# A change to a kernel

A Trainium2 kernel in raw Bass. Each change is traced through the code before it is run; then its result is given, and at the end why.

## The inputs

From the reference program:

~~~python
kernel_name = 'mk_conv_attn_hybrid_d2_conv_nchw96_8a6215'
~~~

The reference program's inputs, by name, type and shape:

~~~text
x: float32 [16, 96, 64, 64]
L0_conv_in_proj_w: float32 [384, 96]
L0_conv_conv2d_w: float32 [192, 1, 3, 3]
L0_conv_m_in_proj_w: float32 [384, 192]
L0_conv_m_conv1d_w: float32 [192, 1, 3]
L0_conv_m_conv1d_b: float32 [192]
L0_conv_m_x_proj_w: float32 [44, 192]
L0_conv_m_dt_proj_w: float32 [192, 12]
L0_conv_m_dt_proj_b: float32 [192]
L0_conv_m_A_log: float32 [192, 16]
L0_conv_m_D: float32 [192]
L0_conv_m_out_proj_w: float32 [192, 192]
L0_conv_out_proj_w: float32 [96, 192]
L1_attn_w1: float32 [192, 96]
L1_attn_bn1_gamma: float32 [192]
L1_attn_bn1_beta: float32 [192]
L1_attn_bn1_mean: float32 [192]
L1_attn_bn1_var: float32 [192]
L1_attn_r: float32 [192, 192]
L1_attn_i: float32 [192, 192]
L1_attn_rb: float32 [192]
L1_attn_ib: float32 [192]
L1_attn_w2: float32 [96, 192]
L1_attn_bn2_gamma: float32 [96]
L1_attn_bn2_beta: float32 [96]
L1_attn_bn2_mean: float32 [96]
L1_attn_bn2_var: float32 [96]
L1_ffn_W1: float32 [384, 96]
L1_ffn_b1: float32 [384]
L1_ffn_W2: float32 [96, 384]
L1_ffn_b2: float32 [96]
~~~

## The kernel

This version passes the check below. Parts that the changes do not touch are left out, as marked.

~~~python
import concourse.bass as bass
from concourse import mybir
from contextlib import ExitStack
F32 = mybir.dt.float32
BF16 = mybir.dt.bfloat16
F16 = mybir.dt.float16
F8 = mybir.dt.float8e5
ALU = mybir.AluOpType
ACT = mybir.ActivationFunctionType
B, C, H, W = 16, 96, 64, 64
L = H * W
DI = 2 * C
# ... lines 13 to 20 left out
UN = 24
# ... lines 22 to 24 left out
        self.sem, self.names = sem, names.split()
    def after(self, run, name):
        return run * len(self.names) + (self.names.index(name) + 1)
def wait(eng, sem, value):
    if isinstance(value, int) and value <= 0:
        return
    eng.wait_ge(sem, value)
# ... lines 32 to 35 left out
def group_norm_stage(nc, x, group_mean, xn):
    CB = 512
    with ExitStack() as ctx:
        def sb(name, shape, dt=F32):
            return ctx.enter_context(nc.sbuf_tensor(name, shape, dt))
# ... lines 41 to 61 left out
        V = Steps(ctx.enter_context(nc.semaphore("gn_dve")), "stats mv gm dev vv rs norm")
# ... lines 63 to 72 left out
        def _(sp):
            sp.dma_start(gmat[:, :], group_mean).then_inc(s_const, 16)
            def load(g, b):
                wait_step(sp, V, g * 2 + (b - 2), "norm")
# ... lines 77 to 83 left out
        def _(dve):
            dve.wait_ge(s_zero, 2)
            def batch(g, b):
                r = g * 2 + b
                dve.wait_ge(s_load[b], g * 16 + 16)
                for k in range(L // CB):
                    last = nc.vector.bn_stats(stats[:, b, k, :], xg[:, b, k * CB:(k + 1) * CB])
                last.then_inc(V.sem, 1)
                wait_step(dve, V, r, "stats")
                stand_apart(dve, passed)
                nc.vector.bn_aggr(mv[:, b, :], stats[:, b, :, :]).then_inc(V.sem, 1)
                dve.wait_ge(pe_mean, r + 1)
                nc.vector.tensor_copy(gm[:, b, :], ps_m[:, 0:1]).then_inc(V.sem, 1)
                wait_step(dve, V, r, "gm")
                nc.vector.tensor_tensor(dev[:, b, :], mv[:, b, 0:1], gm[:, b, :], ALU.subtract).then_inc(V.sem, 1)
                wait_step(dve, V, r, "dev")
                nc.vector.scalar_tensor_tensor(vv[:, b, :], dev[:, b, :], dev[:, b, :], mv[:, b, 1:2],
                                               ALU.mult, ALU.add).then_inc(V.sem, 1)
                dve.wait_ge(act_sd, r + 1)
                nc.vector.reciprocal(rs[:, b, :], sd[:, b, :]).then_inc(V.sem, 1)
                wait_step(dve, V, r, "rs")
                wait(dve, s_store[b], g * (16 * NCH))
                nc.vector.tensor_scalar(padded[:, b, 1:H + 1, 1:W + 1],
                                        xg[:, b, :].rearrange("c (h w) -> c h w", h=H),
                                        gm[:, b, :], rs[:, b, :], ALU.subtract, ALU.mult).then_inc(V.sem, 1)
            pairs(dve, batch)
        @block.tensor
        def _(pe):
            pe.wait_ge(s_const, 16)
            def batch(g, b):
                r = g * 2 + b
                wait_step(pe, V, r, "mv")
                nc.tensor.matmul(ps_m[:, 0:1], gmat[:, :], mv[:, b, 0:1], start=True, stop=True).then_inc(pe_mean, 1)
                wait_step(pe, V, r, "vv")
# ... lines 118 to 120 left out
        def _(act):
            act.wait_ge(s_zero, 2)
            def batch(g, b):
# ... lines 124 to 126 left out
                wait_step(act, V, r, "norm")
# ... lines 128 to 134 left out
def scan_stage(nc, xn, w, delta):
    with ExitStack() as ctx:
        def sb(name, shape, dt=F32):
            return ctx.enter_context(nc.sbuf_tensor(name, shape, dt))
        def sem(name):
            return ctx.enter_context(nc.semaphore(name))
# ... lines 141 to 184 left out
        with nc.Block() as block:
# ... lines 186 to 197 left out
            def _(dve):
                dve.wait_ge(s_w, 15 * 16)
                for t in range(9):
                    nc.vector.tensor_tensor(taps[:, t, :, :], taps[:, t, :, :], win[:, :, :], ALU.mult)
# ... lines 202 to 226 left out
        PE = Steps(sem("pe_pre"), "xm0 xm1 xm2 xp dt0 dt1 dt2 z0 z1 z2 g0 g1 g2")
# ... lines 228 to 231 left out
        DV = Steps(sem("dve_pre"), "keep hist a0 b0 c0 a1 b1 c1 a2 b2 c2 xp m0 m1 m2")
# ... lines 233 to 250 left out
        with nc.Block() as block:
# ... lines 252 to 276 left out
            def _(pe):
# ... lines 278 to 280 left out
                def conv_product(par, n):
# ... lines 282 to 289 left out
                    last = n in (8, 17, 35)
                    ins = mm(out, taps[:, tap, group, :], win_[:, dy:dy + ROWS, dx:dx + W], first, last)
                    if last:
# ... lines 293 to 306 left out
                def body(r, par, t, k, conv, pre, S, post):
                    i1, q, nx = r + 1, r - 1, 1 - par
                    for s in range(UN):
                        U = r * UN + s
                        if S:
# ... lines 312 to 314 left out
                            wait(pe, u_ready, U)
# ... lines 316 to 318 left out
                            wait(pe, c_copied, U)
# ... lines 320 to 322 left out
                        if (S and s >= 2) or (post and s < 2):
                            late = s < 2
                            rr, pv, sv = (r - 1, 1 - par, s + UN - 2) if late else (r, par, s - 2)
                            tile, first, last = sv // 8, sv % 8 == 0, sv % 8 == 7
# ... lines 327 to 330 left out
                            wait(pe, ps_ready, U - 1)
                            mm(ps_y[:, (3 * pv + tile) % 2, :], ident[:, :], ps[:, sv % 2, :], first, last)\
# ... lines 333 to 411 left out
            def _(act):
# ... lines 413 to 416 left out
                def body(r, par, t, k, conv, pre, S, post):
                    i1, q, nx = r + 1, r - 1, 1 - par
                    for s in range(UN):
                        U = r * UN + s
                        if S:
# ... lines 422 to 424 left out
                            wait(act, h_ready, U - 1)
# ... lines 426 to 429 left out
                            wait(act, c_ready, U + 1)
                            wait(act, p_ready, U - 1)
# ... lines 432 to 501 left out
            def _(dve):
                def keep_states(U, sv, pv):
                    wait(dve, h_ready, U + 1)
                    nc.vector.tensor_scalar(hst[:, 2 * sv:2 * sv + 2], h[:, sv % 2, :, TC - 1], keepcol[:, 1 - pv, :],
                                            None, ALU.mult).then_inc(hst_kept, 1)
                def body(r, par, t, k, conv, pre, S, post):
                    i1, q, nx = r + 1, r - 1, 1 - par
                    for s in range(UN):
                        U = r * UN + s
                        if pre and s == 0:
# ... lines 512 to 514 left out
                            wait_step(dve, DV, i1 - 1, "c2")
                            nc.vector.tensor_scalar(xh[:, :, 0:2], xh[:, :, TC:TC + 2], keepcol[:, nx, :], None, ALU.mult)\
                              .then_inc(DV.sem, 1)
                        if S:
# ... lines 519 to 521 left out
                            wait(dve, b_ready, U + 1)
                            dtx_b = dtx[:, par, tile:tile + 1, :].to_broadcast([128, 2, TC])
                            nc.vector.tensor_tensor(u[:, s % 2, :, :], ps_b[:, :, :], dtx_b, ALU.mult).then_inc(u_ready, 1)
                            wait(dve, da_ready, U + 1)
                            wait(dve, p_ready, U - 1)
                            wait(dve, u_ready, U + 1)
                            wait(dve, hst_kept, U - (UN - 1))
                            for j in range(2):
                                ins = nc.vector.tensor_tensor_scan(
                                    h[:, s % 2, j, :], da[:, s % 2, j, :], u[:, s % 2, j, :],
                                    hst[:, 2 * s + j:2 * s + j + 1], ALU.mult, ALU.add)
                            ins.then_inc(h_ready, 1)
                            if s >= 1 and pre:
                                keep_states(U - 1, s - 1, par)
                        if s == 0 and S and not (isinstance(r, int) and r == 0):
                            keep_states(U - 1, UN - 1, 1 - par)
                        for tile, at, mine in ((0, 10, S), (1, 18, S), (2, 1, post)):
                            if s == at and mine:
                                rr, pv = (r, par) if tile < 2 else (r - 1, 1 - par)
                                wait(dve, y_summed, rr * UN + 8 * (tile + 1))
                                nc.vector.scalar_tensor_tensor(
                                    xs[:, pv, tile, :], xs[:, pv, tile, :], cols[:, tile, 4:5],
                                    ps_y[:, (3 * pv + tile) % 2, :], ALU.mult, ALU.add).then_inc(y_out, 1)
                        if post:
                            for n in {4: (0,), 5: (1, 2)}.get(s, ()):
                                wait_step(dve, PEQ, q, f"mo{n}")
                                nc.vector.tensor_tensor(gs[:, nx, n, :], (bank_b, bank_a, bank_b)[n], gs[:, nx, n, :],
                                                        ALU.mult).then_inc(DVQ.sem, 1)
                        if pre:
                            if s in (2, 3, 4):
# ... lines 552 to 556 left out
                                nc.vector.tensor_scalar(o, xh[:, n, 2:TC + 2], cols[:, n, 2:3], None, ALU.mult)\
                                  .then_inc(DV.sem, 1)
                                wait_step(dve, DV, i1, f"a{n}")
                                nc.vector.scalar_tensor_tensor(o, xh[:, n, 1:TC + 1], cols[:, n, 1:2], o,
                                                               ALU.mult, ALU.add).then_inc(DV.sem, 1)
                                wait_step(dve, DV, i1, f"b{n}")
                                nc.vector.scalar_tensor_tensor(o, xh[:, n, 0:TC], cols[:, n, 0:1], o,
                                                               ALU.mult, ALU.add).then_inc(DV.sem, 1)
# ... lines 565 to 570 left out
                            if s == 11:
                                wait(dve, u_ready, UN * (i1 - 1))
                                for n in T:
                                    wait_step(dve, AC, i1, f"ex{n}")
                                    nc.vector.tensor_scalar(dtx[:, nx, n, :], ab[:, n, :], 1.0, 1.0, ALU.add, ALU.subtract)\
                                      .then_inc(DV.sem, 1)
                        for n, at, mine in ((0, 19, pre), (1, 6, S), (2, 9, S)):
                            if s == at and mine:
                                of, pv = (i1, nx) if n == 0 else (r, par)
                                wait_step(dve, PO, of, f"d{n}")
                                nc.vector.tensor_tensor(dtx[:, pv, n, :], dt_[:, pv, n, :], xs[:, pv, n, :], ALU.mult)\
# ... lines 582 to 585 left out
            def _(pool):
# ... lines 587 to 589 left out
                def body(r, par, t, k, conv, pre, S, post):
                    i1, q, nx = r + 1, r - 1, 1 - par
                    for s in range(UN):
                        U = r * UN + s
                        if S:
                            wait(pool, h_ready, U + 1)
                            wait(pool, c_copied, U + 1)
                            wait(pool, ps_ready, U)
                            tt(p[:, :, :], h[:, s % 2, :, :], cc[:, s % 2, :, :], ALU.mult).then_inc(p_ready, 1)
                            wait(pool, p_ready, U + 1)
                            wait(pool, y_summed, U - 1)
                            tt(ps[:, s % 2, :], p[:, 0, :], p[:, 1, :], ALU.add).then_inc(ps_ready, 1)
                        for tile, at, mine in ((0, 10, S), (1, 18, S), (2, 1, post)):
                            if s == at and mine:
# ... lines 604 to 606 left out
                                tt(zs[:, pv, tile, :], xs[:, pv, tile, :], zs[:, pv, tile, :], ALU.mult)\
                                    .then_inc(yz_ready, 1)
                        if pre:
                            if s == 8:
                                wait_step(pool, AC, i1, "hi")
                                tt(rest[:, :], xp[0:64, :], parts[:, 0, :], ALU.subtract).then_inc(PO.sem, 1)
                            if s == 11:
                                wait_step(pool, AC, i1, "mid")
                                tt(rest[:, :], rest[:, :], parts[:, 1, :], ALU.subtract).then_inc(PO.sem, 1)
                            if s in E_AT:
                                n = E_AT.index(s)
                                wait_step(pool, DV, i1, f"m{n}")
                                tt(dtx[:, nx, n, :], ab[:, n, :], dtx[:, nx, n, :], ALU.subtract).then_inc(PO.sem, 1)
                        for n, at, mine in ((0, 15, pre), (1, 2, S), (2, 5, S)):
# ... lines 621 to 623 left out
                            if s == at:
                                wait_step(pool, AC, of, f"ln{n}")
                                wait_step(pool, PO, of, f"e{n}")
                                tt(lg[:, n, :], lg[:, n, :], dtx[:, pv, n, :], ALU.add).then_inc(PO.sem, 1)
                            if s == at + 1:
                                wait_step(pool, PO, of, f"l{n}")
                                tt(dt_[:, pv, n, :], dt_[:, pv, n, :], lg[:, n, :], ALU.add).then_inc(PO.sem, 1)
# ... lines 631 to 635 left out
def chunk_steps(eng, step, steps_after):
    for i in range(2 * NCH):
        step(0, i)
    with eng.Fori(1, G - 1) as g:
        for i in range(2 * NCH):
            step(g, i)
    for i in range(2 * NCH + steps_after):
        step(G - 1, i)
# ... lines 644 to 648 left out
def spectrum_in_stage(nc, x, delta, w, spec):
    NJ = NF // NCH
    with ExitStack() as ctx:
        def sb(name, shape, dt=F32):
            return ctx.enter_context(nc.sbuf_tensor(name, shape, dt))
        def sem(name):
            return ctx.enter_context(nc.semaphore(name))
        def pb(name, shape):
            return ctx.enter_context(nc.psum_tensor(name, shape, F32))
# ... lines 658 to 712 left out
        def _(pool):
# ... lines 714 to 716 left out
            def step(g, i):
                at = chunk_behind(g, i, 0)
                if at:
# ... lines 720 to 727 left out
                    nc.gpsimd.tensor_tensor(ts[:, k % 2, :].rearrange("c (a n) -> c a n", a=NJ), tokens, change, ALU.add)\
                      .then_inc(added, 1)
            chunk_steps(pool, step, 0)
        @block.vector
        def _(dve):
# ... lines 733 to 735 left out
            nc.vector.tensor_tensor(bn[:, 0, :], bn[:, 0, :], bn[:, 3, :], ALU.mult).then_inc(s_set, 1)
            dve.wait_ge(s_set, 5)
            nc.vector.tensor_tensor(w1[0:C, :], w1[0:C, :], bn[0:C, 0, :], ALU.mult).then_inc(s_set, 1)
            nc.vector.tensor_tensor(bn[:, 2, :], bn[:, 2, :], bn[:, 0, :], ALU.mult).then_inc(s_set, 1)
            dve.wait_ge(s_set, 7)
            nc.vector.tensor_tensor(w1[C:C + 1, :], bn[C:C + 1, 1, :], bn[C:C + 1, 2, :], ALU.subtract).then_inc(s_set, 1)
            def step(g, i):
                at = chunk_behind(g, i, 4)
                if at:
# ... lines 745 to 748 left out
                    nc.vector.tensor_tensor(tp[0:C, k % 2, :], tn[:, k % 4, :], lv[:, k % 4, :], ALU.mult)\
# ... lines 750 to 766 left out
            chunk_steps(dve, step, 6)
        @block.scalar
        def _(act):
            act.wait_ge(s_w, 5 * 16)
            act.wait_ge(s_set, 2)
            nc.scalar.activation(bn[:, 3, :], bn[:, 3, :], ACT.Sqrt, bias=eps[:, :]).then_inc(s_set, 1)
            def step(g, i):
                at = chunk_behind(g, i, 2)
                if at:
                    c, k, r = at
                    wait(act, copied, c + 1)
                    wait(act, varred, c - 1)
                    nc.scalar.activation(sq[:, k % 2, :], tn[:, k % 4, :], ACT.Square).then_inc(squared, 1)
                at = chunk_behind(g, i, 5)
                if at:
                    c, k, r = at
                    wait(act, four, (c - 1) * 2)
                    for hf in range(2):
                        wait(act, hid, c * 2 + (hf + 1))
                        nc.scalar.activation(h0[:, k % 2, hf, :, :],
                                             ps_h[:, hf, 0:2 * DI].rearrange("p (a c) -> p a c", a=2), ACT.Relu)\
                          .then_inc(relued, 1)
                at = chunk_behind(g, i, 2)
                if at:
                    c, k, r = at
                    wait(act, varred, c + 1)
                    wait(act, normed, c - 3)
                    nc.scalar.activation(lv[:, k % 4, :], ps_v[:, k % 2, :], ACT.Ln, bias=eps[0:C, :]).then_inc(logged, 1)
                    if k % 2 == 1:
                        wait(act, logged, c + 1)
                        pair = lv[:, k % 4 - 1:k % 4 + 1, :]
                        nc.scalar.activation(pair, pair, ACT.Exp, scale=-0.5).then_inc(exped, 2)
            chunk_steps(act, step, 5)
        @block.tensor
        def _(pe):
            pe.wait_ge(s_w, 5 * 16)
            pe.wait_ge(s_set, 8)
            def mm(out_, lhsT, rhs):
                return nc.tensor.matmul(out_, lhsT, rhs, start=True, stop=True)
            def step(g, i):
                at = chunk_behind(g, i, 1)
                if at:
                    c, k, r = at
                    wait(pe, added, c + 1)
                    wait(pe, copied, c - 1)
                    mm(ps_c[:, k % 2, :], cen[:, :], ts[:, k % 2, :]).then_inc(centred, 1)
                at = chunk_behind(g, i, 5)
                if at:
                    c, k, r = at
                    wait(pe, normed, c + 1)
                    for hf in range(2):
                        wait(pe, relued, c * 2 + (hf - 1))
                        for a in range(2):
                            pair = 2 * hf + a
                            ins = mm(ps_h[:, hf, a * DI:(a + 1) * DI], tp[:, k % 2, pair * 128:(pair + 1) * 128], w1[:, :])
                        ins.then_inc(hid, 1)
                at = chunk_behind(g, i, 2)
                if at:
                    c, k, r = at
                    wait(pe, squared, c + 1)
                    wait(pe, logged, c - 1)
                    mm(ps_v[:, k % 2, :], avg[:, :], sq[:, k % 2, :]).then_inc(varred, 1)
                at = chunk_behind(g, i, 6)
                if at:
                    c, k, r = at
                    for hf in range(2):
                        wait(pe, relued, c * 2 + (hf + 1))
                        wait(pe, fcopied, c * 2 + (hf - 1))
                        mm(ps_f[:, hf, 0:2 * DI], f1[:, :], h0[:, k % 2, hf, :, :].rearrange("p a c -> p (a c)"))\
                            .then_inc(four, 1)
            chunk_steps(pe, step, 6)
def spectrum_mix_stage(nc, spec, w, back):
    K8 = 8
    N2 = 2 * DI
    NE = 33
    with ExitStack() as ctx:
        def sb(name, shape, dt=F32):
            return ctx.enter_context(nc.sbuf_tensor(name, shape, dt))
        def sem(name):
            return ctx.enter_context(nc.semaphore(name))
        at = sb("b2_at", [128, 4, K8, N2])
        dt_ = sb("b2_dt", [128, 4, K8, N2])
# ... lines 849 to 860 stand in the diff
        s_w = sem("b2_w_in")
# ... lines 862 to 870 stand in the diff
        SLOT = [0, 0] + list(range(1, 32))
        spec_v = spec.rearrange("g r k n b c -> g r n k (b c)")
        back_v = back.rearrange("g r n k b c -> g (r n) k (b c)")
        def pair_steps(eng, step, steps_after):
            for i in range(NE):
                step(0, i)
            with eng.Fori(1, G - 1) as g:
                for i in range(NE):
                    step(g, i)
            for i in range(NE + steps_after):
                step(G - 1, i)
        def behind(g, i, lag):
            trip, e = (i - lag) // NE, (i - lag) % NE
            if isinstance(g, int) and not 0 <= g + trip < G:
                return None
            return g * NE + (i - lag), g + trip, e, e % 3
        @block.sync
# ... lines 888 to 894 stand in the diff
                                        (coef[64:128, 1, :, :], w["rd"].to_broadcast([64, 2, DI])),
                                        (coef[0:64, 2, :, :], w["rb"].to_broadcast([64, 2, DI])),
                                        (coef[64:128, 2, :, :], w["ib"].to_broadcast([64, 2, DI]))])
            assert n_w == 144
            def load(g, q):
                wait(sp, fwd_done, g * NE - NE + (K8 * q + K8 + 1))
                for ri in range(2):
                    sp.dma_start(at[64 * ri:64 * ri + 64, q, :, :], spec_v[g, ri, :, q * K8:(q + 1) * K8, :])\
                      .then_inc(loaded[q], 16)
            for q in range(4):
                load(0, q)
            with sp.Fori(1, G) as g:
                for q in range(4):
                    load(g, q)
        @block.scalar
        def _(act):
            def step(g, i):
# ... lines 912 to 918 stand in the diff
                now = behind(g, i, 3)
                if now and now[2] >= 1:
                    n, pair, e, m = now
                    q, k = SLOT[e] // K8, SLOT[e] % K8
                    if k == 0 or e == 1:
                        wait(act, stored[q], pair * 16)
                    wait(act, inv_done, n + 1)
                    nc.scalar.activation(dt_[:, q, k, :], ps_d[:, e % 2, 0:N2], ACT.Copy).then_inc(d_done, 1)
                    if k == K8 - 1:
                        wait(act, d_done, pair * 32 + e)
                        act.dma_start(back_v[pair, :, q * K8:(q + 1) * K8, :], dt_[:, q, :, :]).then_inc(stored[q], 16)
            pair_steps(act, step, 3)
            for q in range(4):
                act.wait_ge(stored[q], G * 16)
        @block.tensor
        def _(pe):
            pe.wait_ge(s_w, 144)
            def step(g, i):
                now = behind(g, i, 0)
                if now:
# ... lines 939 to 955 stand in the diff
            dve.wait_ge(s_w, 144)
            c1, c2 = (coef[:, j, :, :].rearrange("p b c -> p (b c)") for j in range(2))
            def step(g, i):
                now = behind(g, i, 0)
# ... lines 960 to 987 stand in the diff
            c3 = coef[:, 2, :, :].rearrange("p b c -> p (b c)")
            def step(g, i):
                now = behind(g, i, 0)
                if now:
# ... lines 992 to 1001 stand in the diff
    with ExitStack() as ctx:
        def sb(name, shape, dt=F32):
            return ctx.enter_context(nc.sbuf_tensor(name, shape, dt))
        def sem(name):
            return ctx.enter_context(nc.semaphore(name))
        def pb(name, shape):
            return ctx.enter_context(nc.psum_tensor(name, shape, F32))
        dd = sb("b3_dd", [128, 2, NF // 2, DI])
        xt = sb("b3_xt", [C, 2, L])
        dl = sb("b3_dl", [C, NCH, TC])
        ot = sb("b3_out", [C, L])
        t1 = sb("b3_t1", [C, 8, TC])
        tn = sb("b3_tn", [C, 4, TC])
        lv = sb("b3_lv", [C, 4, TC])
        sq = sb("b3_sq", [C, 2, TC])
        xq = sb("b3_xq", [C, 2, TC], F8)
        ysb = sb("b3_y", [C, 2, 2, TC])
        ob = sb("b3_ob", [C, 2, TC])
        y16 = sb("b3_y16", [128, 3, TC], F16)
        r16 = sb("b3_r16", [128, 3, TC], F16)
        h8 = sb("b3_h8", [128, 2, 3, TC], F8)
        g16 = sb("b3_g16", [C, TC], F16)
        o16 = sb("b3_o16", [C, 2, TC], F16)
        cen = sb("b3_cen", [C, C])
        avg = sb("b3_avg", [C, C])
        fi = sb("b3_fi", [128, 128])
        w2 = sb("b3_w2", [C, 2, C])
        bn = sb("b3_bn", [C, 4])
        wf1 = sb("b3_wf1", [C, 4 * C])
        wf2 = sb("b3_wf2", [128, 3, C])
        bf1 = sb("b3_bf1", [128, 3])
        bf2 = sb("b3_bf2", [C, 1])
        wq1 = sb("b3_wq1", [C, 4 * C], F8)
        wq2 = sb("b3_wq2", [128, 3, C], F8)
        bq1 = sb("b3_bq1", [128, 3], F8)
        bq2 = sb("b3_bq2", [C, 1], F8)
        eps = sb("b3_eps", [C, 1])
        ps_y = pb("b3_ps_y", [C, 2, TC])
        ps_o = pb("b3_ps_o", [C, TC])
        ps_c = pb("b3_ps_c", [C, TC])
        ps_v = pb("b3_ps_v", [C, TC])
        ps_f = pb("b3_ps_f", [128, 2, TC])
        ps_g = pb("b3_ps_g", [C, TC])
        s_w, s_set, s_setv = sem("b3_w_in"), sem("b3_set"), sem("b3_setv")
        dd_in = [sem(f"b3_dd_in{b}") for b in range(2)]
        xt_in = [sem(f"b3_xt_in{b}") for b in range(2)]
        dl_in, stored = sem("b3_dl_in"), sem("b3_stored")
        passed = sem("b3_passed")
        added, finished = sem("b3_added"), sem("b3_finished")
        inversed, mixed, centred, varred, up, down = (sem("b3_pe_" + n) for n in
                                                      ("inversed", "mixed", "centred", "varred", "up", "down"))
        y0, scaled, squared, logged, exped, up16, down16 = (sem("b3_act_" + n) for n in
                                                            ("y0", "scaled", "squared", "logged", "exped", "up16",
                                                             "down16"))
        y1, summed, copied, quant, relued, cast8, o_done = (sem("b3_dve_" + n) for n in
                                                            ("y1", "summed", "copied", "quant", "relued", "cast8",
                                                             "o"))
        block = ctx.enter_context(nc.Block())
        xv = x.rearrange("(g b) c l -> g b c l", b=2)
        ov = out.rearrange("(g b) c l -> g b c l", b=2)
        dv = delta.rearrange("(g k) b c n -> g b c k n", k=NCH)
        def of_chunk(tokens, k):
            return tokens.rearrange("c (n1 n2) -> c n2 n1", n2=NF)[:, NJ * k:NJ * (k + 1), :]
        def by_n2(tile):
            return tile.rearrange("c (a n) -> c a n", a=NJ)
        @block.sync
        def _(sp):
            n_w = load_consts(sp, s_w, [
                (cen[:, :], w["centre"]), (avg[:, :], w["average"]), (fi[:, :], w["idft1"]),
                (w2[:, 0, :], w["w2"][0]), (w2[:, 1, :], w["w2"][1]), (bn[:, :], w["bn2"]), (wf1[:, :], w["wf1"]),
                (wf2[:, :, :].rearrange("p a b -> p (a b)"), w["wf2"]), (bf1[:, :], w["bf1"]), (bf2[:, :], w["bf2"])])
            assert n_w == 160
            def load(g, b):
                r = g * 2 + b
                wait(sp, inversed, (r - 1) * NCH)
                for par in range(2):
                    for ri in range(2):
                        p0 = 64 * par + 32 * ri
                        sp.dma_start(dd[p0:p0 + 32, b, :, :], back[g, ri, par::2, :, b, :].rearrange("n k c -> k n c"))\
                          .then_inc(dd_in[b], 16)
# ... lines 1082 to 1091 left out
        def _(pool):
            nc.gpsimd.memset(eps[:, :], BN_EPS).then_inc(s_set, 1)
            def add(b, part):
                sl = slice(part * TC, (part + 1) * TC)
                nc.gpsimd.tensor_tensor(xt[:, b, sl], xt[:, b, sl], dl[:, part, :], ALU.add).then_inc(added, 1)
            pool.wait_ge(xt_in[0], 16)
            pool.wait_ge(dl_in, 16)
            for part in range(NCH):
                add(0, part)
            def step(g, i):
                now = chunk_behind(g, i, 0)
                if now and i % NCH >= 4 and chunk_behind(g, i, -NCH):
# ... lines 1104 to 1107 left out
                    for part in range(2):
                        add(n % 2, 2 * (i % NCH - 4) + part)
                late = chunk_behind(g, i, 8)
                if late:
# ... lines 1112 to 1115 left out
                    nc.gpsimd.tensor_tensor(of_chunk(ot[:, :], k % NCH), by_n2(t1[:, k % 8, :]), by_n2(o16[:, k % 2, :]),
                                            ALU.add).then_inc(finished, 1)
# ... lines 1118 to 1121 left out
            chunk_steps(pool, step, 8)
            pool.wait_ge(stored, B * 16)
        @block.scalar
        def _(act):
# ... lines 1126 to 1136 left out
            def step(g, i):
# ... lines 1138 to 1171 left out
                if at and at[1] % 2 == 1:
                    c, k, r = at
                    wait(act, logged, c + 1)
                    pair = lv[:, k % 4 - 1:k % 4 + 1, :]
                    nc.scalar.activation(pair, pair, ACT.Exp, scale=-0.5).then_inc(exped, 2)
            chunk_steps(act, step, 7)
        @block.vector
        def _(dve):
# ... lines 1180 to 1187 left out
            nc.vector.tensor_tensor(bn[:, 0:1], bn[:, 0:1], bn[:, 3:4], ALU.mult).then_inc(s_setv, 1)
# ... lines 1189 to 1191 left out
            nc.vector.tensor_tensor(bn[:, 2:3], bn[:, 2:3], bn[:, 0:1], ALU.mult).then_inc(s_setv, 1)
            dve.wait_ge(s_setv, 5)
            nc.vector.tensor_tensor(bn[:, 1:2], bn[:, 1:2], bn[:, 2:3], ALU.subtract).then_inc(s_setv, 1)
            def cast_first_layer(at, tiles):
                if at:
                    c, k, r = at
                    for m in tiles:
                        wait(dve, up16, c * 3 + (m + 1))
                        wait(dve, cast8, c * 3 + (m - 2))
                        nc.vector.tensor_scalar(r16[:, m, :], y16[:, m, :], bf1[:, m:m + 1], 0.0,
                                                ALU.add, ALU.max).then_inc(relued, 1)
# ... lines 1203 to 1207 left out
            def step(g, i):
                at = chunk_behind(g, i, 5)
                if at:
# ... lines 1211 to 1215 left out
                    nc.vector.tensor_tensor(xq[:, k % 2, :], tn[:, k % 4, :], lv[:, k % 4, :], ALU.mult, saturate=False)\
# ... lines 1217 to 1232 left out
                if at:
# ... lines 1234 to 1238 left out
                    nc.vector.tensor_tensor(by_n2(t1[:, k % 8, :]), of_chunk(xt[:, k // NCH, :], k % NCH),
                                            by_n2(ob[:, k % 2, :]), ALU.add).then_inc(summed, 1)
                at = chunk_behind(g, i, 7)
                if at:
# ... lines 1243 to 1245 left out
                    nc.vector.tensor_scalar(o16[:, k % 2, :], g16[:, :], bf2[:, :], None, ALU.add).then_inc(o_done, 1)
            chunk_steps(dve, step, 7)
        @block.tensor
        def _(pe):
# ... lines 1250 to 1261 left out
            def step(g, i):
# ... lines 1263 to 1278 left out
                    c, k, r = at
                    wait(pe, summed, c + 1)
                    wait(pe, copied, c)
                    mm(ps_c[:, :], cen[:, :], t1[:, k % 8, :]).then_inc(centred, 1)
                first_layer(chunk_behind(g, i, 6), (2,))
                at = chunk_behind(g, i, 3)
                if at:
                    c, k, r = at
                    wait(pe, squared, c + 1)
                    wait(pe, logged, c)
                    mm(ps_v[:, :], avg[:, :], sq[:, k % 2, :]).then_inc(varred, 1)
                at = chunk_behind(g, i, 1)
                if at:
                    c, k, r = at
                    wait(pe, y0, c + 1)
                    wait(pe, y1, c + 1)
                    wait(pe, scaled, c)
                    mm(ps_o[:, :], w2[:, 0, :], ysb[:, k % 2, 0, :], True, False)
                    mm(ps_o[:, :], w2[:, 1, :], ysb[:, k % 2, 1, :], False, True).then_inc(mixed, 1)
                at = chunk_behind(g, i, 7)
                if at:
                    c, k, r = at
                    wait(pe, cast8, c * 3 + 3)
                    wait(pe, down16, c)
                    stand_apart(pe, passed)
                    for m in range(3):
                        ins = mm(ps_g[:, :], wq2[:, m, :], h8[:, k % 2, m, :], m == 0, m == 2)
                    ins.then_inc(down, 1)
            chunk_steps(pe, step, 7)
def build(nc, w, out):
    xn = nc.dram_tensor("xn_chunks", (RUNS, 2, C, HALO), F32, kind="Internal").ap()
    delta = nc.dram_tensor("delta_chunks", (RUNS, 2, C, TC), F32, kind="Internal").ap()
    spec = nc.dram_tensor("spectrum", (G, 2, 32, NF, 2, DI), F32, kind="Internal").ap()
    back = nc.dram_tensor("spectrum_back", (G, 2, NF, 32, 2, DI), F32, kind="Internal").ap()
    group_norm_stage(nc, w["x"], w["group_mean"], xn)
    scan_stage(nc, xn, w, delta)
    spectrum_in_stage(nc, w["x"], delta, w, spec)
    spectrum_mix_stage(nc, spec, w, back)
    output_stage(nc, w["x"], delta, back, w, out)
def _constants(np, bf16):
    c = {}
    eye = np.eye
    c["group_mean"] = np.kron(eye(C // 3), np.full((3, 3), 1 / 3))
    c["centre"] = eye(C) - 1 / C
    c["average"] = np.full((C, C), 1 / C)
    c["ident"] = eye(128)
    keep = np.ones((128, RUNS))
    keep[:, ::NCH] = 0
    c["keep"] = keep
    sel = np.zeros((C, 3, NS, 128))
    for n in range(NS):
        for part in range(3):
            sel[32 * part + n, 0, n, :] = 1
            sel[32 * part + 16 + n, 1, n, :] = 1
            sel[32 * part + n, 2, n, :64] = 1
            sel[32 * part + 16 + n, 2, n, 64:] = 1
    ang1 = 2 * np.pi / NF * np.outer(np.arange(NF), np.arange(NF))
    f = np.zeros((NF, NF))
    f[:, :32] = np.cos(ang1[:, :32])
    f[:, 32] = np.cos(ang1[:, 32])
    f[:, 33:] = -np.sin(ang1[:, 1:32])
    c["dft1"] = np.kron(eye(2), f)
    c["idft1"] = np.kron(eye(2), f.T)
    fwd = np.zeros((128, 33, 2, 128))
    inv = np.zeros((128, 33, 128))
    n2 = np.arange(NF)[:, None]
    k2 = np.arange(NF)[None, :]
    for e, k1 in enumerate([0, 32] + list(range(1, 32))):
        a = 2 * np.pi * ((n2 * (k1 + NF * k2)) % L) / L
        co, si = np.cos(a) / NF, np.sin(a) / NF
        re = slice(64, 128) if k1 == 32 else slice(0, 64)
        fwd[re, e, 0, :] = np.concatenate([co, co], 1)
        fwd[re, e, 1, :] = np.concatenate([si, -si], 1)
        if k1 not in (0, 32):
            fwd[64:, e, 0, :] = np.concatenate([si, si], 1)
            fwd[64:, e, 1, :] = np.concatenate([-co, co], 1)
        cr, sr = co.T, si.T
        inv[:64, e, re] = cr
        inv[64:, e, re] = -sr
        if k1 not in (0, 32):
# ... lines 1359 to 1366 stand in the diff
def _layouts(np, a):
    f = np.float32
    def tiles(v):
        return np.stack([v[:128], v[:128], np.concatenate([v[128:], v[128:]])], 1)
    def mix(m):
        t = m.T
        o = np.zeros((128, 6, 128), f)
        o[:, 0] = t[:128, :128]
        o[:64, 1] = t[128:, :128]
        o[64:, 2] = t[128:, :128]
        o[:, 3, :64] = t[:128, 128:]
        o[:, 4, 64:] = t[:128, 128:]
        o[:64, 5, :64] = t[128:, 128:]
        o[64:, 5, 64:] = t[128:, 128:]
        return o
    def outs(m):
        o = np.zeros(m.shape[:-1] + (3, 128), f)
        o[..., 0, :] = m[..., :128]
        o[..., 1, :64] = m[..., 128:]
        o[..., 2, 64:] = m[..., 128:]
        return o
    w = {}
    w["x"] = a["x"].reshape(B, C, L)
    ip = a["L0_conv_in_proj_w"]
    w["win"] = outs(ip[:DI].T).reshape(C, -1)
    w["wgate"] = outs(ip[DI:].T).reshape(C, -1)
    w["conv"] = np.moveaxis(outs(a["L0_conv_conv2d_w"].reshape(DI, 9).T), 1, 0)
    mi = a["L0_conv_m_in_proj_w"]
    w["wm"] = np.stack([mix(mi[:DI]), mix(mi[DI:])], 1).reshape(128, -1)
    w["wmo"] = mix(a["L0_conv_m_out_proj_w"]).reshape(128, -1)
    op = a["L0_conv_out_proj_w"].T
    wo = np.zeros((128, 3, C), f)
    wo[:, 0] = op[:128]
    wo[:64, 1] = op[128:]
    wo[64:, 2] = op[128:]
    w["wout"] = wo.reshape(128, -1)
    xw = a["L0_conv_m_x_proj_w"].T
    xp = np.zeros((128, 3, C), f)
    for b in range(2):
        for dst, src, n in ((16 * b, 12, 16), (32 + 16 * b, 28, 16), (64 + 16 * b, 0, 12)):
            xp[:, b, dst:dst + n] = xw[:128, src:src + n]
            xp[64 * b:64 * b + 64, 2, dst:dst + n] = xw[128:, src:src + n]
    w["xpw"] = xp.reshape(128, -1)
    dw = a["L0_conv_m_dt_proj_w"].T
    dt = np.zeros((C, 3, 128), f)
    dt[64:76, 0] = dw[:, :128]
    dt[80:92, 1] = dw[:, :128]
    dt[64:76, 2, :64] = dw[:, 128:]
    dt[80:92, 2, 64:] = dw[:, 128:]
    w["dtw"] = dt.reshape(C, -1)
    cols = np.concatenate([a["L0_conv_m_conv1d_w"].reshape(DI, 3), a["L0_conv_m_conv1d_b"][:, None],
                           a["L0_conv_m_D"][:, None], a["L0_conv_m_dt_proj_b"][:, None]], 1)
    w["cols"] = tiles(cols).reshape(128, -1)
    w["a_log"] = tiles(a["L0_conv_m_A_log"]).reshape(128, -1)
    w["w1"] = a["L1_attn_w1"].T
    w["bn1"] = np.stack([a["L1_attn_bn1_" + n] for n in ("gamma", "beta", "mean", "var")])[None]
    for n, v in (("rd", np.diagonal(a["L1_attn_r"])), ("id", np.diagonal(a["L1_attn_i"])),
                 ("rb", a["L1_attn_rb"]), ("ib", a["L1_attn_ib"])):
        w[n] = np.stack([v, v])[None]
    w["w2"] = a["L1_attn_w2"].T.reshape(2, C, C)
    w["bn2"] = np.stack([a["L1_attn_bn2_" + n] for n in ("gamma", "beta", "mean", "var")], 1)
    w["wf1"] = a["L1_ffn_W1"].T
    w["wf2"] = a["L1_ffn_W2"].T.reshape(3, 128, C).transpose(1, 0, 2).reshape(128, -1)
    w["bf1"] = a["L1_ffn_b1"].reshape(3, 128).T
    w["bf2"] = a["L1_ffn_b2"][:, None]
    return w
def kernel(**inputs):
    import numpy as np
    import ml_dtypes
    import concourse.bacc as bacc
    from concourse.bass_utils import run_bass_kernel_spmd
    nc = bacc.Bacc("TRN2", target_bir_lowering=False, num_devices=1)
    given = {k: np.asarray(v) for k, v in inputs.items()}
    host = {**_layouts(np, given), **_constants(np, ml_dtypes.bfloat16)}
    arrays, w = {}, {}
    for name, v in host.items():
        v = np.ascontiguousarray(v)
        arrays[f"in_{name}"] = v
        w[name] = nc.dram_tensor(f"in_{name}", v.shape, mybir.dt.from_np(v.dtype), kind="ExternalInput").ap()
    out = nc.dram_tensor("out", (B, C, L), F32, kind="ExternalOutput").ap()
    build(nc, w, out)
    r = run_bass_kernel_spmd(nc, [arrays], core_ids=[0])
    return r.results[0]["out"].reshape(B, C, H, W)
~~~

## The check

Each version is built for the chip and then run in the instruction-level simulator with its race detector on. The run must end, and the outputs must be finite and agree with the reference within bounds. A version can fail by a data race, a semaphore race, a deadlock, NaN or inf, wrong values, a read of memory that it has not written, or a refusal by the build. The simulator fills memory that was never written with NaN and refuses most reads of bytes that still belong to an earlier tile.

## Change 1, to the kernel above

~~~diff
--- before.py
+++ after.py
@@ -849,12 +849,10 @@
         fwd = sb("b2_fwd", [128, NE, 2, 128])
         inv = sb("b2_inv", [128, NE, 128])
         coef = sb("b2_coef", [128, 3, 2, DI])
-        sign = sb("b2_sign", [128, 1])
+        inv_q = sb("b2_inv_q", [128, NE, 128])
         U = sb("b2_u", [128, 3, N2])
-        V = sb("b2_v", [128, 3, N2])
         P = sb("b2_p", [128, 3, N2])
         Q = sb("b2_q", [128, 3, N2])
-        Z = sb("b2_z", [128, 3, N2])
         ps_r = ctx.enter_context(nc.psum_tensor("b2_ps_r", [128, 3, TC], F32))
         ps_i = ctx.enter_context(nc.psum_tensor("b2_ps_i", [128, 3, TC], F32))
         ps_d = ctx.enter_context(nc.psum_tensor("b2_ps_d", [128, 2, TC], F32))
@@ -862,9 +860,9 @@
         loaded = [sem(f"b2_loaded{q}") for q in range(4)]
         stored = [sem(f"b2_stored{q}") for q in range(4)]
         fwd_done, inv_done = sem("b2_fwd"), sem("b2_inv")
-        u_done, v_done, p_done, z_done = (sem("b2_" + n) for n in ("u", "v", "p", "z"))
+        u_done, v_done, p_done, q_done = (sem("b2_" + n) for n in ("u", "v", "p", "q"))
         rectified = sem("b2_rectified")
-        biased, subbed = sem("b2_biased"), sem("b2_subbed")
+        biased = sem("b2_biased")
         d_done = sem("b2_d")
         block = ctx.enter_context(nc.Block())
         K1 = [0, 32] + list(range(1, 32))
@@ -888,7 +886,7 @@
         def _(sp):
             n_w = load_consts(sp, s_w, [(fwd[:, :, :, :].rearrange("p e a m -> p (e a m)"), w["dft2"]),
                                         (inv[:, :, :].rearrange("p e m -> p (e m)"), w["idft2"]),
-                                        (sign[:, :], w["sign"]),
+                                        (inv_q[:, :, :].rearrange("p e m -> p (e m)"), w["idft2q"]),
                                         (coef[0:64, 0, :, :], w["rd"].to_broadcast([64, 2, DI])),
                                         (coef[64:128, 0, :, :], w["id"].to_broadcast([64, 2, DI])),
                                         (coef[0:64, 1, :, :], w["id"].to_broadcast([64, 2, DI])),
@@ -912,7 +910,7 @@
                 now = behind(g, i, 1)
                 if now:
                     n, pair, e, m = now
-                    wait(act, subbed, n + 1)
+                    wait(act, q_done, n + 1)
                     nc.scalar.activation(Q[:, m, :], Q[:, m, :], ACT.Relu)
                     wait(act, p_done, n + 1)
                     nc.scalar.activation(P[:, m, :], P[:, m, :], ACT.Relu).then_inc(rectified, 1)
@@ -939,17 +937,21 @@
                     n, pair, e, m = now
                     q, k = SLOT[e] // K8, SLOT[e] % K8
                     pe.wait_ge(loaded[q], pair * 32 + 32)
-                    wait(pe, v_done, n - 2)
+                    wait(pe, u_done, n - 2)
+                    wait(pe, q_done, n - 2)
                     nc.tensor.matmul(ps_r[:, m, 0:N2], fwd[:, e, 0, :], at[:, q, k, :], start=True, stop=True)
                     nc.tensor.matmul(ps_i[:, m, 0:N2], fwd[:, e, 1, :], at[:, q, k, :], start=True, stop=True)\
                       .then_inc(fwd_done, 1)
                 now = behind(g, i, 3)
                 if now:
                     n, pair, e, m = now
-                    wait(pe, z_done, n + 1)
+                    wait(pe, rectified, n + 1)
                     wait(pe, d_done, pair * 32 + (max(e, 1) - 2))
-                    nc.tensor.matmul(ps_d[:, max(e, 1) % 2, 0:N2], inv[:, e, :], Z[:, m, :],
-                                     start=(e != 1), stop=(e != 0)).then_inc(inv_done, 1)
+                    od = ps_d[:, max(e, 1) % 2, 0:N2]
+                    last = nc.tensor.matmul(od, inv[:, e, :], P[:, m, :], start=(e != 1), stop=(e == 1))
+                    if e >= 2:
+                        last = nc.tensor.matmul(od, inv_q[:, e, :], Q[:, m, :], start=False, stop=True)
+                    last.then_inc(inv_done, 1)
             pair_steps(pe, step, 3)
         @block.vector
         def _(dve):
@@ -960,28 +962,18 @@
                 if now:
                     n, pair, e, m = now
                     wait(dve, fwd_done, n + 1)
-                    wait(dve, subbed, n - 2)
-                    wait(dve, p_done, n - 2)
+                    wait(dve, q_done, n - 2)
                     nc.vector.tensor_tensor(U[:, m, :], ps_r[:, m, 0:N2], c1, ALU.mult).then_inc(u_done, 1)
-                    nc.vector.tensor_tensor(V[:, m, :], ps_i[:, m, 0:N2], c2, ALU.mult).then_inc(v_done, 1)
-                now = behind(g, i, 2)
-                if now:
-                    n, pair, e, m = now
-                    wait(dve, rectified, n + 1)
-                    wait(dve, inv_done, n - 2)
-                    if e < 2:
-                        nc.vector.tensor_copy(Z[:, m, :], P[:, m, :]).then_inc(z_done, 1)
-                    else:
-                        nc.vector.scalar_tensor_tensor(Z[:, m, :], Q[:, m, :], sign[:, :], P[:, m, :],
-                                                       ALU.mult, ALU.add).then_inc(z_done, 1)
+                    nc.vector.tensor_tensor(ps_i[:, m, 0:N2], ps_i[:, m, 0:N2], c2, ALU.mult).then_inc(v_done, 1)
                 now = behind(g, i, 1)
                 if now:
                     n, pair, e, m = now
                     wait(dve, biased, n + 1)
                     wait(dve, v_done, n + 1)
-                    wait(dve, z_done, n - 2)
-                    nc.vector.tensor_tensor(P[:, m, :], U[:, m, :], V[:, m, :], ALU.add).then_inc(p_done, 1)
-            pair_steps(dve, step, 2)
+                    wait(dve, inv_done, n - 2)
+                    nc.vector.tensor_tensor(Q[:, m, :], U[:, m, :], ps_i[:, m, 0:N2], ALU.subtract).then_inc(q_done, 1)
+                    nc.vector.tensor_tensor(P[:, m, :], U[:, m, :], ps_i[:, m, 0:N2], ALU.add).then_inc(p_done, 1)
+            pair_steps(dve, step, 1)
         @block.gpsimd
         def _(pool):
             pool.wait_ge(s_w, 144)
@@ -992,10 +984,6 @@
                     n, pair, e, m = now
                     wait(pool, u_done, n + 1)
                     nc.gpsimd.tensor_tensor(U[:, m, :], U[:, m, :], c3, ALU.add).then_inc(biased, 1)
-                    wait(pool, biased, n + 1)
-                    wait(pool, v_done, n + 1)
-                    wait(pool, z_done, n - 2)
-                    nc.gpsimd.tensor_tensor(Q[:, m, :], U[:, m, :], V[:, m, :], ALU.subtract).then_inc(subbed, 1)
             pair_steps(pool, step, 0)
 def output_stage(nc, x, delta, back, w, out):
     NJ = NF // NCH
@@ -1359,8 +1347,9 @@
             inv[:64, e, 64:] = sr
             inv[64:, e, 64:] = cr
     c["dft2"] = fwd.reshape(128, -1)
-    c["idft2"] = inv.reshape(128, -1)
-    c["sign"] = np.concatenate([np.ones((64, 1)), -np.ones((64, 1))])
+    c["idft2"] = inv.reshape(128, -1).copy()
+    inv[64:] *= -1
+    c["idft2q"] = inv.reshape(128, -1)
     c = {k: v.astype(np.float32) for k, v in c.items()}
     c["sel"] = sel.reshape(C, -1).astype(bf16)
     return c
~~~

### Trace

1. The hunks in order.
 - Allocation: `sign`, `V` and `Z` go; `inv_q` [128,33,128] comes.
 - Semaphores: `z_done` and `subbed` go; `q_done` comes.
 - SP: the `sign` load becomes an `inv_q` load.
 - ACT: the wait before the Q relu moves from `subbed` to `q_done`.
 - PE forward: `wait(pe, v_done, n - 2)` becomes waits on `u_done` and `q_done`, both n - 2.
 - PE inverse: waits on `rectified`; reads P and, for e >= 2, also Q, accumulating in `ps_d`.
 - DVE: V is formed in place in `ps_i`; the Z block goes; Q and P are both computed here; one trailing step instead of two.
 - Pool: the subtraction goes.
 - Host: `idft2` is copied, `idft2q` is added, `sign` is removed.

2. Space. In bytes per partition: `at` and `dt_` take 49152 each, `fwd` 33792, `inv` and `inv_q` 16896 each, `coef` 4608, and U, P, Q 4608 each. The sum is 184320, which is 180 KiB, below the roughly 208 KiB usable. PSUM holds 3 + 3 + 2 = 8 banks with TC = 4096/8 = 512 fp32. Both totals fit.

3. Loads. The list has `fwd`, `inv`, `inv_q` and six coefficient loads, so 9 * 16 = 144, matching `assert n_w == 144`. PE waits for 144 before it reads `inv_q`. `w["idft2q"]` comes from `_constants` with 33 * 128 columns. Every byte is written first.

4. Does the host algebra hold? The old Z was P + sign * Q with sign -1 on rows 64 to 127. The new product is inv.T P + inv_q.T Q, where `inv[64:] *= -1` negates exactly those rows. `idft2` was taken with `.copy()` beforehand, so it stays positive. For e < 2 the old Z was P, and the new code issues only the P product. The values agree.

5. Accumulation flags. e = 0: bank 1, start True, stop False. e = 1: bank 1, start False, stop True. e = 2: bank 0, start True/stop False, then start False/stop True. e = 32: bank 0 likewise. `last.then_inc` gives one `inv_done` per n in every case, on the last matmul, and the Trainium skill (TensorE page) says MATMULs complete in program order. The ACT copy at `inv_done` n + 1 therefore sees the full sum, and `d_done` still guards the bank.

6. Operand legality. `ps_i` times `c2` has one PSUM input and one SBUF input, and writes fp32 to PSUM. Q and P read U from SBUF and `ps_i` from PSUM. Each takes at most one PSUM tensor, and Pool touches only U and `coef`. The in-place V is read after `wait(dve, v_done, n + 1)`. All are allowed.

7. Are the P and Q slots safe? `wait(dve, inv_done, n - 2)` before Q(n) means that inverse n - 3 has finished. For n = 5 it needs 3, so inverse 2 is done with slot 2. Inverse 2 itself waited for `rectified` 3, which follows both relus on the in-order ACT queue. The relu on Q waits `q_done` n + 1, and the relu on P waits `p_done` n + 1. Inverse n reads both after `rectified` n + 1. This closes even for e < 2, where PE does not read Q.

8. Can the chain lock up? DVE step 5 does U(5), then Q(4), which needs `inv_done` 2, hence inverse 1, issued at PE step 4. That needs `rectified` 2 and forward 4 before it on the queue; forward 4 needs `q_done` 2, which is Q(1) at DVE step 2. All are earlier. At the tail, one DVE step after the last pair finishes P(263), and PE and ACT run three. No cycle appears.

9. Who still reads `ps_i[:, m]` when PE rewrites it? Before, `ps_i` was read only by the V multiply, and `v_done` covered it. Now it has three DVE uses per n: the in-place multiply, the read by Q, then the read by P. The PE guard is `wait(pe, q_done, n - 2)`. For n = 3 it needs `q_done` 1, so Q(0) has completed. The next DVE instruction, `P[:, m, :], U[:, m, :], ps_i[:, m, 0:N2], ALU.add` for n = 0, reads bank 0 of `ps_i` and signals `p_done`, which PE does not await here.

10. Could another PE wait cover P(0) before forward 3? `u_done` 1 is U(0), earlier than Q(0). `loaded[q]` is a DMA; its reload depends only on `fwd_done`. PE's inverse 0, which needs `rectified` 1 and so P(0), sits at i = 3 after forward 3 in the same step. Nothing before forward 3 passes through P(0).

11. A middle trip, n = 40: forward 40 waits for `q_done` 38, which is Q(37). The latest inverse issued before it is n = 36, at step 39, and it implies P(36) only. P(37) reads `ps_i` bank 37 % 3 = 1, and forward 40 writes bank 40 % 3 = 1. The same gap recurs up to n = 263, where Q(260) is awaited and P(260) is not. The forward `ps_r` matmul ahead of the `ps_i` one adds delay but no order. The Trainium skill (PSUM page) says a TensorE write and a VectorE read of the same bank and quadrant at once is a collision, and that the two engines need a semaphore.

12. U reuse. U(n) waits `q_done` n - 2, while P(n - 3) also reads U slot m. Both instructions are on the strict FIFO VectorE queue, with later-issued Q(n - 2) and P(n - 2) between them. The skill warns specifically about same-engine read after write. Pool's in-place add to U(n) waits for `u_done` n + 1, after that write.

13. Weighing. Space, algebra, flags, operands and progress hold. A surviving fault is the unordered pair P(n - 3) reading `ps_i[:, m]` and forward n writing it, present from n = 3 on every schedule as a missing order. Wrong values would be only a consequence of an unlucky overlap. The forecast is that the race detector reports a data race on `b2_ps_i`.

Verdict before the run: it fails with a data race (chance of passing: 5 in 100).

### Result

The version failed with a data race.

~~~text
PsumBankConflict: PSUM bank conflict (core 0): PE WRITE(b2_ps_i) and the earlier DVE READ(b2_ps_i) both use PSUM bank 3, partitions 0-31, and nothing orders them: the earlier instruction is DVE instruction #8414 and engine PE is only synchronized with DVE instructions through #8413.
Prior Instruction I-12364 : DVE TensorTensor out=[dt.float32@b2_p_set:[[1152, 128], [1, 384]]] in=[dt.float32@b2_u_set:[[1152, 128], [1, 384]], dt.float32@b2_ps_i_set:[[1536, 128], [1, 384]]] op=AluOpType.add  update:S[b2_p]++1
Current Instruction I-11346 :  PE Matmult out=[dt.float32@b2_ps_i_set:[[1536, 128], [1, 384]]] in=[dt.float32@b2_at_set+768:[[12288, 128], [1, 384]], dt.float32@b2_fwd_set+896:[[8448, 128], [1, 128]]] start_tensor_calc=True stop_tensor_calc=True tile_size=(128, 128) tile_position=(0, 0)  update:S[b2_fwd]++1
~~~

## Trying a fix

Step 9 found it. DVE #8414 is the P add reading `b2_ps_i`; PE is synchronized only through #8413, Q. Offsets +768 and +896 give e = 3, bank 3 being `ps_i` slot 0. Forward n must await P(n - 3): `p_done` n - 2.

~~~diff
--- before.py
+++ after.py
@@ -939,5 +939,5 @@
                     pe.wait_ge(loaded[q], pair * 32 + 32)
                     wait(pe, u_done, n - 2)
-                    wait(pe, q_done, n - 2)
+                    wait(pe, p_done, n - 2)
                     nc.tensor.matmul(ps_r[:, m, 0:N2], fwd[:, e, 0, :], at[:, q, k, :], start=True, stop=True)
                     nc.tensor.matmul(ps_i[:, m, 0:N2], fwd[:, e, 1, :], at[:, q, k, :], start=True, stop=True)\
~~~

P(n - 3) is the last reader of its `ps_i` slot and follows Q(n - 3) on the DVE queue, so `p_done` n - 2 covers both. Through `fwd_done` n + 1 it also orders U(n) after P(n - 3). P(n - 3) is issued at DVE step n - 2 and needs only inverses up to n - 6, so no cycle appears. No space or load count changes. A hidden second fault is the remaining risk. Chance of passing: 92 in 100.

The patched version passed the check.

The run confirms that waiting for `p_done` removes the reported conflict and that no further fault shows in the check; the patched version was not run on a chip. The patch cures the fault and keeps all of the change. It also holds back the `ps_r` matmul of forward n, which does not touch `ps_i`, until P(n - 3) is done. PE's `u_done` wait is now redundant. DVE's `wait(dve, q_done, n - 2)` needs no mending, because `fwd_done` n + 1 follows `p_done` n - 2.

## Why change 1 failed

A bank may be rewritten only after its last reader has finished, and a wait on an earlier reader's semaphore proves nothing about a later one. Before the change only the V multiply read `ps_i`, and `wait(pe, v_done, n - 2)` covered it. By the Trainium skill's PSUM page, a chip would raise `PSUM_COLLISION` and could give wrong data when the two accesses overlap.

The trace in hindsight. The forecast was right. Steps 9 and 10 decided it, and step 11's later instances follow by the same arithmetic. On step 12: in the failing version only the order of the DVE queue put U(n) after P(n - 3), because U(n) waited on `q_done` and on a forward that did not follow P(n - 3).

To carry over. When a change gives a PSUM tile further readers, check that the next write of that bank by another engine is ordered after every one of them, directly or through other waits. Where the readers run on one in-order engine, a wait that follows the completion of the last one is enough.
